# A change to a kernel

A Trainium2 kernel in raw Bass. Each change is traced through the code before it is run; then its result is given, and at the end why.

## The inputs

From the reference program:

~~~python
kernel_name = 'mk_perceiver_d4_seqx_r4_9edc8f'
~~~

The reference program's inputs, by name, type and shape:

~~~text
x: float32 [64, 32, 256]
ctx_1024: float32 [64, 257, 256]
fside_1x1xSxS2_0: float32 [1, 1, 32, 257]
mask_BxS2_ik0: int32 [64, 257]
mask_Bx1x1xS2_bf1: bool [64, 1, 1, 257]
L0_xattn_Wq_c: float32 [256, 256]
L0_xattn_bq_c: float32 [256]
L0_xattn_Wk_s: float32 [256, 256]
L0_xattn_bk_s: float32 [256]
L0_xattn_Wv_s: float32 [256, 256]
L0_xattn_bv_s: float32 [256]
L0_xattn_Wq_s: float32 [256, 256]
L0_xattn_bq_s: float32 [256]
L0_xattn_Wk_c: float32 [256, 256]
L0_xattn_bk_c: float32 [256]
L0_xattn_Wv_c: float32 [256, 256]
L0_xattn_bv_c: float32 [256]
L0_xattn_Wg: float32 [256, 512]
L0_xattn_bg: float32 [256]
L0_attn_w_q: float32 [256, 256]
L0_attn_w_k: float32 [256, 256]
L0_attn_w_v: float32 [256, 256]
L0_attn_w_o: float32 [256, 256]
L0_attn_b_o: float32 [256]
L0_ffn_ln_scale: float32 [256]
L0_ffn_ln_bias: float32 [256]
L0_ffn_attn_w: float32 [256, 256]
L0_ffn_attn_b: float32 [256]
L0_ffn_gate_w: float32 [8, 256]
L0_ffn_w1: float32 [8, 256, 1024]
L0_ffn_b1: float32 [8, 1024]
L0_ffn_w2: float32 [8, 1024, 256]
L0_ffn_b2: float32 [8, 256]
L0_ffn_next_w: float32 [256, 256]
L0_ffn_next_b: float32 [256]
L1_xattn_Wq: float32 [256, 256]
L1_xattn_bq: float32 [256]
L1_xattn_Wk: float32 [256, 256]
L1_xattn_bk: float32 [256]
L1_xattn_Wv: float32 [256, 256]
L1_xattn_bv: float32 [256]
L1_xattn_Wo: float32 [256, 256]
L1_xattn_bo: float32 [256]
L1_attn_Wq: float32 [512, 256]
L1_attn_bq: float32 [512]
L1_attn_Wk: float32 [512, 256]
L1_attn_bk: float32 [512]
L1_attn_Wv: float32 [512, 256]
L1_attn_bv: float32 [512]
L1_attn_Wo: float32 [256, 512]
L1_attn_bo: float32 [256]
L1_ffn_gamma: float32 [256]
L1_ffn_beta: float32 [256]
L1_ffn_w_q: float32 [2048, 256]
L1_ffn_keys: float32 [8, 64, 2, 128]
L1_ffn_key_in: float32 [4096, 256]
L1_ffn_key_out: float32 [4096, 256]
L2_xattn_Wq: float32 [256, 256]
L2_xattn_bq: float32 [256]
L2_xattn_Wk: float32 [256, 256]
L2_xattn_bk: float32 [256]
L2_xattn_Wv: float32 [256, 256]
L2_xattn_bv: float32 [256]
L2_xattn_Wo: float32 [256, 256]
L2_xattn_bo: float32 [256]
L2_attn_q_w: float32 [256, 256]
L2_attn_q_b: float32 [256]
L2_attn_k_w: float32 [256, 256]
L2_attn_k_b: float32 [256]
L2_attn_v_w: float32 [256, 256]
L2_attn_v_b: float32 [256]
L2_attn_o_w: float32 [256, 256]
L2_attn_o_b: float32 [256]
L2_ffn_router_w: float32 [8, 256]
L2_ffn_experts_bias: float32 [8]
L2_ffn_w1: float32 [8, 256, 512]
L2_ffn_w3: float32 [8, 256, 512]
L2_ffn_w2: float32 [8, 512, 256]
L2_ffn_sw1: float32 [1, 256, 512]
L2_ffn_sw3: float32 [1, 256, 512]
L2_ffn_sw2: float32 [1, 512, 256]
L3_xattn_Wq: float32 [256, 16, 16]
L3_xattn_Wk: float32 [256, 16, 16]
L3_xattn_Wv: float32 [256, 16, 16]
L3_xattn_Wo: float32 [16, 16, 256]
L3_attn_W_kqv: float32 [256, 768]
L3_attn_b_kqv: float32 [768]
L3_attn_W_proj: float32 [256, 256]
L3_attn_b_proj: float32 [256]
L3_attn_slopes: float32 [16]
L3_ffn_router_w: float32 [8, 256]
L3_ffn_router_bias: float32 [8]
L3_ffn_sw1: float32 [256, 512]
L3_ffn_sw3: float32 [256, 512]
L3_ffn_sw2: float32 [512, 256]
L3_ffn_ew1: float32 [8, 256, 256]
L3_ffn_ew2: float32 [8, 256, 256]
~~~

## The kernel

This version passes the check below. Parts that the changes do not touch are left out, as marked.

~~~python
from contextlib import ExitStack
import numpy as np
import concourse.bass as bass
from concourse import mybir
from concourse.alu_op_type import AluOpType as ALU
ACT = mybir.ActivationFunctionType
F32 = mybir.dt.float32
BF16 = mybir.dt.bfloat16
I32 = mybir.dt.int32
U8 = mybir.dt.uint8
U32 = mybir.dt.uint32
X = mybir.AxisListType.X
# ... lines 13 to 16 left out
S = 32
KEYS = 257
T = B * S
NT = T // P
# ... lines 21 to 62 left out
    where, at = {}, 0
# ... lines 64 to 68 left out
class Core:
    def __init__(self, nc, inputs, x_sb, const, where, packs):
# ... lines 71 to 74 left out
        self.rows_flat = nc.dram_tensor("rows_by_expert", (REGION_BLOCKS * P, ROW), F32, kind="Internal").ap()
        self.rows_by_expert = self.rows_flat.rearrange("(b p) d -> b p d", p=P)
        self.y_by_choice = nc.dram_tensor("y_by_choice", (DUMP + ROUTED_BLOCKS * P, D), F32, kind="Internal").ap()
        self.rows_cleared = nc.alloc_semaphore("rows_cleared")
    def table(self, name, rows=P):
        at, n = self.where[name]
# ... lines 81 to 107 left out
    engine.nop(nofuse=True)
# ... lines 109 to 113 left out
def after(engine, sem, count, alone=False):
# ... lines 115 to 120 left out
def staged_tiles(engine, turn, count=NT, first=1):
# ... lines 122 to 141 left out
def self_attention(core, tag, rope=False, alibi=False):
# ... lines 143 to 147 left out
    with ExitStack() as ctx:
        def sb(name, shape, dt=F32):
            return ctx.enter_context(nc.sbuf_tensor(f"{tag}_{name}", shape, dt))
        def ps(name, shape):
            return ctx.enter_context(nc.psum_tensor(f"{tag}_{name}", shape, F32))
# ... lines 153 to 234 left out
        def _(pe):
# ... lines 236 to 250 left out
            def turn_rows(i):
                if there(i, -1):
                    pe.wait_ge(s["ctx_normed"], i)
                    after(pe, s["xnT_ready"], i + XA if there(i, XA - 1) else NT)
                if there(i, XA):
                    pe.wait_ge(s["xn_ready"], i + XA + 1)
                    after(pe, s["xnT_ready"], i + XA)
                    after(pe, s["ctxT_ready"], i - 1)
                    for c in range(C):
                        last = nc.tensor.transpose(ps_t[:, 0, c, :], xn[:, c * P:c * P + P], ident)
                if there(i, -1):
                    after(pe, s["ctxT_ready"], i - 1)
                    rows = mixed[:].rearrange("p r g d -> p (r g d)")
                    for c in range(C):
                        last = nc.tensor.transpose(ps_t[:, 1, c, :], rows[:, c * P:c * P + P], ident)
                last.then_inc(s["turned"], 1)
# ... lines 267 to 318 left out
            def turn(i, par):
# ... lines 320 to 325 left out
                if there(i, -1) or there(i, XA):
                    turn_rows(i)
# ... lines 328 to 486 left out
def cross_attention(core, tag, mask=None, mask_type=None):
# ... lines 488 to 490 left out
    with ExitStack() as ctx:
        def sb(name, shape, dt=F32):
            return ctx.enter_context(nc.sbuf_tensor(f"{tag}_{name}", shape, dt))
        def ps(name, shape):
            return ctx.enter_context(nc.psum_tensor(f"{tag}_{name}", shape, F32))
# ... lines 496 to 978 left out
def complex_attention(core, tag):
# ... lines 980 to 984 left out
    with ExitStack() as ctx:
        def sb(name, shape, dt=F32):
            return ctx.enter_context(nc.sbuf_tensor(f"{tag}_{name}", shape, dt))
        def ps(name, shape):
            return ctx.enter_context(nc.psum_tensor(f"{tag}_{name}", shape, F32))
# ... lines 990 to 1240 left out
def gated_cross_attention(core, tag):
# ... lines 1242 to 1244 left out
    with ExitStack() as ctx:
        def sb(name, shape, dt=F32):
            return ctx.enter_context(nc.sbuf_tensor(f"{tag}_{name}", shape, dt))
        def ps(name):
            return ctx.enter_context(nc.psum_tensor(f"{tag}_{name}", [P, 512], F32))
# ... lines 1250 to 1676 left out
def fixed_experts_ffn(core, tag):
# ... lines 1678 to 1680 left out
    U = NT // E
    N = U * P
    w = "L0_ffn_"
    with ExitStack() as ctx:
        def sb(name, shape, dt=F32):
            return ctx.enter_context(nc.sbuf_tensor(f"{tag}_{name}", shape, dt))
        def ps(name, shape):
            return ctx.enter_context(nc.psum_tensor(f"{tag}_{name}", shape, F32))
# ... lines 1689 to 1703 left out
        flatT, xn2T, xaT = sb("flatT", [P, C, N]), sb("xn2T", [P, C, N]), sb("xaT", [P, C, N])
        hT = sb("hT", [P, HC, N])
        eoT = sb("eoT", [P, C, N])
        y = sb("y", [P, U, D])
        ps_t, ps_a = ps("ps_t", [P, 4, P]), ps("ps_a", [P, C, N])
        ps_h = ps("ps_h", [P, HC // 2, 2, N])
        ps_e, ps_y = ps("ps_e", [P, C, N]), ps("ps_y", [P, U, D])
# ... lines 1711 to 1907 left out
def normed_features(core, tag, xnT_all, router=None, prefetch=None):
    nc = core.nc
    E = 8
    with ExitStack() as ctx:
        def sb(name, shape, dt=F32):
            return ctx.enter_context(nc.sbuf_tensor(f"{tag}_{name}", shape, dt))
        def ps(name, shape):
            return ctx.enter_context(nc.psum_tensor(f"{tag}_{name}", shape, F32))
        s = semaphores(nc, tag, """stats_ready mean_ready var_ready rstd_ready xn_ready weights_loaded
            xn_turned xnT_ready bank_read logits_ready logits_kept""")
# ... lines 1918 to 1920 left out
        if router:
            weights, bias_row, kind, gates = router
# ... lines 1923 to 1951 left out
        def _(pe):
# ... lines 1953 to 1960 left out
            def router_logits(slot, i):
                if router:
                    after(pe, s["logits_kept"], i - 1)
# ... lines 1964 to 1970 left out
        def _(act):
# ... lines 1972 to 1977 left out
            def keep_logits(slot, i):
                if router:
                    act.wait_ge(s["logits_ready"], i + 1)
                    nc.scalar.copy(logits[:, i, :], ps_r[:, slot]).then_inc(s["logits_kept"], 1)
            tiles_led(act, keep_xnT, keep_logits)
            if router and kind == "sigmoid":
                act.wait_ge(s["logits_kept"], NT)
                nc.scalar.activation(e[:], logits[:], ACT.Exp, scale=-1.0).then_inc(then["exp_ready"], 1)
            if router and kind == "softmax":
# ... lines 1987 to 1989 left out
        def _(dve):
# ... lines 1991 to 2008 left out
            dve.wait_ge(s["logits_kept"], NT)
            chosen = logits
            if kind == "sigmoid":
# ... lines 2012 to 2025 left out
                last = nc.vector.tensor_tensor(one_hot[:, k], place_f[:, :, k].unsqueeze(2).broadcast_to([P, NT, E]),
                                               core.table("iota")[:, 0:E].unsqueeze(1).broadcast_to([P, NT, E]),
                                               ALU.is_equal)
            step(last, "hot")
            if kind == "softmax":
                step(nc.vector.memset(weigh[:, :, 0], 1.0), "ones")
                step(nc.vector.tensor_tensor(weigh[:, :, 1], top[:, :, 1], top[:, :, 0], ALU.subtract), "gap")
                dve.wait_ge(then["exps"], 1)
            else:
                for k in range(2):
                    step(nc.vector.tensor_tensor(gates[:, :, 0:E], one_hot[:, k], sig[:], ALU.mult),
                         f"picked_{k + 1}")
                    step(nc.vector.tensor_reduce(weigh[:, :, k], gates[:, :, 0:E], X, ALU.add), f"weigh_{k + 1}")
            step(nc.vector.tensor_tensor(total[:], weigh[:, :, 0], weigh[:, :, 1], ALU.add), "total")
            if kind == "sigmoid":
                step(nc.vector.tensor_scalar(enough[:], total[:], 1e-9, None, ALU.is_gt), "enough")
                step(nc.vector.tensor_scalar(total[:], total[:], 1e-9, None, ALU.add), "total_plus")
            step(nc.vector.reciprocal(total[:], total[:]), "inverse")
            step(nc.vector.tensor_tensor(share[:], weigh[:], total[:].unsqueeze(2).broadcast_to([P, NT, 2]),
                                         ALU.mult), "share")
            if kind == "sigmoid":
                step(nc.vector.tensor_scalar(share[:], share[:], 0.5, None, ALU.subtract), "shifted")
                step(nc.vector.tensor_tensor(share[:], share[:], enough[:].unsqueeze(2).broadcast_to([P, NT, 2]),
                                             ALU.mult), "masked")
                step(nc.vector.tensor_scalar(share[:], share[:], 0.5, None, ALU.add), "shared")
            for k in range(2):
                last = nc.vector.tensor_tensor(one_hot[:, k], one_hot[:, k],
                                               share[:, :, k].unsqueeze(2).broadcast_to([P, NT, E]), ALU.mult)
            step(last, "weighed")
            nc.vector.tensor_tensor(gates[:, :, 0:E], one_hot[:, 0], one_hot[:, 1], ALU.add)
            nc.vector.memset(gates[:, :, E], 1.0)
ROUTED_BLOCKS = (2 * T + 8 * (P - 1)) // P
EXPERT_BLOCKS = T // P
REGION_BLOCKS = 8 * EXPERT_BLOCKS + 8
ROW = D + 2
DUMP = 2 * T
class BlockWeights:
    def __init__(self, core, ctx, tag, count, hidden, names, swiglu):
        nc = core.nc
        self.count, self.hidden, self.swiglu, self.ups = count, hidden, swiglu, 2 if swiglu else 1
        self.loaded = nc.alloc_semaphore(f"{tag}_loaded")
        self.up = ctx.enter_context(nc.sbuf_tensor(f"{tag}_w_up", [P, count, self.ups, C, hidden], F32))
        self.down = ctx.enter_context(nc.sbuf_tensor(f"{tag}_w_down", [P, count, hidden // P, D], F32))
        self.views = [core.inputs[k].rearrange("e (c p) n -> e p c n", p=P) for k in names]
        self.all_loaded = 16 * (self.ups + 1) * count
    def load(self, sp, first):
        for e in range(self.count):
            for k in range(self.ups):
                sp.dma_start(self.up[:, e, k], self.views[k][first + e]).then_inc(self.loaded, 16)
            sp.dma_start(self.down[:, e], self.views[self.ups][first + e]).then_inc(self.loaded, 16)
def sorted_experts_ffn(core, tag, router, routed, shared, trailing, out=None):
    nc = core.nc
    E = 8
    RB = ROUTED_BLOCKS
    RING = 4
    GT = 4
    NG = NT // GT
    weights_name, bias_name, kind = router
    order = ([("shared", i) for i in range(NT - trailing)] + [("routed", b) for b in range(RB)]
             + [("shared", i) for i in range(NT - trailing, NT)])
    N = len(order)
    FIRST = NT - trailing
# ... lines 2088 to 2093 stand in the diff
        def ps(name, shape):
            return ctx.enter_context(nc.psum_tensor(f"{tag}_{name}", shape, F32))
        s = semaphores(nc, tag, """stats_ready mean_ready var_ready rstd_ready xn_ready weights_loaded
            xn_turned xnT_ready logits_ready logits_kept tokens_named first_named
            chosen_ready ranked positions_ready experts_ready blocks_ready dump_ready scattered
            turned xsT_ready gate_up_ready up_ready activated hidden_ready hidden_turned hiddenT_ready
            down_ready y_ready home_named home_ready first_added combined x_stored""")
        rows_loaded = [nc.alloc_semaphore(f"{tag}_rows_loaded{k}") for k in range(RING)]
        y_stored = [nc.alloc_semaphore(f"{tag}_y_stored{k}") for k in range(RING)]
        y_loaded = [nc.alloc_semaphore(f"{tag}_y_loaded{k}") for k in range(NG)]
        then = semaphores(nc, tag + "g", """exp_ready one_plus sigmoid_ready chosen_by top_ready place_ready
            placed hot cleared chosen counted ranks picked placed_at
            counts counts_rounded counts_whole blocks_whole blocks_counted block_ends
            block_starts offsets limits expert_past expert_sum expert_capped expert_hot picked_block block_sum
            block_at picked_limit limit_sum slot_scaled slot_row past_limit
            ones gap exps weigh_1 weigh_2 total enough total_plus inverse share shifted masked shared""")
        wr = BlockWeights(core, ctx, tag + "r", E, *routed[1:])
        ws = BlockWeights(core, ctx, tag + "s", 1, *shared[1:])
        rows_by_expert, y_by_choice = core.rows_by_expert, core.y_by_choice
        HMAX = max(wr.hidden, ws.hidden)
        stats, mean, rstd = sb("stats", [P, NT, 6]), sb("mean", [P, NT, 2]), sb("rstd", [P, NT])
        xn_all = sb("xn_all", [P, NT, ROW])
        xs = sb("xs", [P, RING, ROW])
        xsT = sb("xsT", [P, 2, C, P])
        xnT = sb("xnT", [P, KEPT, C, P])
        hidden = sb("hidden", [P, 2, HMAX])
        hiddenT = sb("hiddenT", [P, 2, HMAX // P, P])
        y = sb("y", [P, RING, D])
        if wr.swiglu:
            chosen_y = wr.up[:].rearrange("p e a c n -> p (e a c n)")[:, 0:NT * 2 * D].rearrange(
                "p (i k d) -> p i k d", i=NT, k=2)
        else:
            chosen_y = sb("chosen_y", [P, NT, 2, D])
        rw, rb = sb("rw", [P, C, E]), sb("rb", [P, E])
        logits, by, e = sb("logits", [P, NT, E]), sb("by", [P, NT, E]), sb("e", [P, NT, E])
        sig, picked = sb("sig", [P, NT, E]), sb("picked", [P, 2, GT, E])
        top, place = sb("top", [P, NT, E]), sb("place", [P, NT, E], U32)
        place_f = sb("place_f", [P, NT, 2])
        weigh, share = sb("weigh", [P, NT, 2]), sb("share", [P, NT, 2])
        one_hot = sb("one_hot", [P, 2, NT, E])
        total, enough = sb("total", [P, NT]), sb("enough", [P, NT])
        chosen_in, earlier_in = sb("chosen_in", [P, NT, E]), sb("earlier_in", [P, NT + 1, E])
        rank = sb("rank", [P, GT, E])
        position = sb("position", [P, 2, NT])
        position_u = sb("position_u", [P, 2, NT], U32)
        counts, rounded = sb("counts", [P, E]), sb("rounded", [P, E])
        counts_i, blocks_i = sb("counts_i", [P, E], I32), sb("blocks_i", [P, E], I32)
        blocks, ends, starts = sb("blocks", [P, E]), sb("ends", [P, E]), sb("starts", [P, E])
        offset, limit = sb("offset", [P, E]), sb("limit", [P, E])
        past, expert_hot = sb("past", [P, RB, E]), sb("expert_hot", [P, RB, E])
        expert_of, expert_i = sb("expert_of", [P, RB]), sb("expert_i", [P, RB], I32)
        block_at, block_i = sb("block_at", [P, RB]), sb("block_i", [P, RB], I32)
        limit_at, slot, dump = sb("limit_at", [P, RB]), sb("slot", [P, RB]), sb("dump", [P, RB])
        filled = sb("filled", [P, RB])
        home, home_u = sb("home", [P, RB]), sb("home_u", [P, RB], U32)
        ps_x, ps_g, ps_u = ps("ps_x", [P, 2, 512]), ps("ps_g", [P, 512]), ps("ps_u", [P, 512])
        ps_h, ps_d, ps_l, ps_r = ps("ps_h", [P, 512]), ps("ps_d", [P, 512]), ps("ps_l", [P, 512]), ps("ps_r", [P, 512])
        ps_logits = [ps_l, ps_d]
        COUNTS = slice(NT * E, NT * E + E)
        ident = core.table("ident")
        block = ctx.enter_context(nc.Block())
        def tiles(g):
# ... lines 2156 to 2162 left out
        turned_blocks = [n for n in range(N) if not is_kept(n)]
# ... lines 2164 to 2232 left out
        def _(pe):
# ... lines 2234 to 2239 left out
            def router_logits(i):
                after(pe, s["logits_kept"], i - 1)
                pe.wait_ge(s["xnT_ready"], i + 1)
                for c in range(C):
                    last = nc.tensor.matmul(ps_logits[i % 2][:, 0:E], normed_rowsT(i)[:, c, :], rw[:, c, :], start=(c == 0),
                                            stop=(c == C - 1))
                last.then_inc(s["logits_ready"], 1)
            def ranks(g):
                pe.wait_ge(s["chosen_ready"], g + 1)
                after(pe, then["ranks"], g)
                at = slice(g * GT * E, (g + 1) * GT * E)
                nc.tensor.matmul(ps_r[:, at], core.table("earlier"),
                                 chosen_in[:, tiles(g), :].rearrange("p t e -> p (t e)"), start=True, stop=False)
                last = nc.tensor.matmul(ps_r[:, at], core.table("ones"),
                                        earlier_in[:, tiles(g), :].rearrange("p t e -> p (t e)"), start=False, stop=True)
                if g == NG - 1:
                    last = nc.tensor.matmul(ps_r[:, COUNTS], core.table("ones"), earlier_in[:, NT, :], start=True,
                                            stop=True)
                last.then_inc(s["ranked"], 1)
            def turn_rows(n):
                if is_kept(n):
                    return
                which, i = order[n]
                m = turned_by(n)
                if which == "routed":
                    pe.wait_ge(rows_loaded[i % RING], 16 * (i // RING + 1))
                    rows = xs[:, i % RING, :]
                else:
                    rows = xn_all[:, i, :]
                if m > 1:
                    pe.wait_ge(s["xsT_ready"], m - 1)
                else:
                    pe.wait_ge(s["xnT_ready"], NT)
                for c in range(C):
                    last = nc.tensor.transpose(ps_x[:, m % 2, c * P:c * P + P], rows[:, c * P:c * P + P], ident)
                last.then_inc(s["turned"], 1)
            def expert_of_block(n):
                if not is_routed(n):
                    return slice(0, 1)
                if order[n][1] == 0:
                    pe.wait_ge(s["experts_ready"], 1)
                    pe.wait_ge(wr.loaded, wr.all_loaded)
                k = order[n][1]
                return bass.ds(pe.value_load(expert_i[0:1, k:k + 1], min_val=0, max_val=E - 1), 1)
            def up(n, at):
                w = weights_of(n)
                if n == 0:
                    pe.wait_ge(ws.loaded, ws.all_loaded)
                if is_kept(n):
                    pe.wait_ge(s["xnT_ready"], order[n][1] + 1)
                else:
                    pe.wait_ge(s["xsT_ready"], turned_by(n) + 1)
                after(pe, s["hidden_ready"], n)
                for a, dst in enumerate((ps_g, ps_u)[:w.ups]):
                    for c in range(C):
                        last = nc.tensor.matmul(dst[:, 0:w.hidden], rowsT(n)[:, c, :],
                                                w.up[:, at, a, c, :].rearrange("p e n -> p (e n)"),
                                                start=(c == 0), stop=(c == C - 1))
                    last.then_inc(s["gate_up_ready" if a == 0 else "up_ready"], 1)
            def turn_hidden(n):
                pe.wait_ge(s["hidden_ready"], n + 1)
                after(pe, s["hiddenT_ready"], n)
                for hc in range(weights_of(n).hidden // P):
                    last = nc.tensor.transpose(ps_h[:, hc * P:hc * P + P], hidden[:, n % 2, hc * P:hc * P + P], ident)
                last.then_inc(s["hidden_turned"], 1)
            def down(n, at):
# ... lines 2306 to 2340 stand in the diff
        @block.scalar
        def _(act):
            def keep_xnT(i):
                act.wait_ge(s["xn_turned"], i + 1)
                after(act, s["logits_ready"], i - 1)
                nc.scalar.copy(normed_rowsT(i).rearrange("p c n -> p (c n)"), ps_x[:, i % 2, 0:D]).then_inc(
                    s["xnT_ready"], 1)
            def keep_logits(i):
                act.wait_ge(s["logits_ready"], i + 1)
                nc.scalar.copy(logits[:, i, :], ps_logits[i % 2][:, 0:E]).then_inc(s["logits_kept"], 1)
                if kind == "sigmoid" and i % GT == GT - 1:
                    act.wait_ge(s["logits_kept"], i + 1)
                    nc.scalar.activation(e[:, tiles(i // GT)], logits[:, tiles(i // GT)], ACT.Exp, scale=-1.0).then_inc(
                        then["exp_ready"], 1)
            def keep_rowsT(n):
                if is_kept(n):
                    return
                m = turned_by(n)
                act.wait_ge(s["turned"], m + 1)
                if m > 1:
                    read = turned_blocks[m - 2] + 1
                    act.wait_ge(s["gate_up_ready"], read)
                    act.wait_ge(s["up_ready"], swiglu_blocks(read))
                else:
                    act.wait_ge(s["logits_ready"], NT)
                nc.scalar.copy(xsT[:, m % 2].rearrange("p c n -> p (c n)"), ps_x[:, m % 2, 0:D]).then_inc(
                    s["xsT_ready"], 1)
            def activate(n):
                w = weights_of(n)
                act.wait_ge(s["gate_up_ready"], n + 1)
                after(act, s["hidden_turned"], n - 1)
                rows = hidden[:, n % 2, 0:w.hidden]
                if w.swiglu:
                    nc.scalar.activation(rows, ps_g[:, 0:w.hidden], ACT.Silu).then_inc(s["activated"], 1)
                else:
                    nc.scalar.activation(rows, ps_g[:, 0:w.hidden], ACT.Gelu).then_inc(s["hidden_ready"], 1)
            for i in range(NT):
# ... lines 2378 to 2390 stand in the diff
        def _(dve):
            def step(ins, name, n=1):
                ins.then_inc(then[name], 1)
                wait(dve, then[name], n)
            def stats_of(g):
                for i in range(GT * g, GT * g + GT):
                    nc.vector.bn_stats(stats[:, i, :], core.x[:, i, :]).then_inc(s["stats_ready"], 1)
                for i in range(GT * g, GT * g + GT):
                    dve.wait_ge(s["stats_ready"], i + 1)
                    nc.vector.bn_aggr(mean[:, i, :], stats[:, i, :]).then_inc(s["mean_ready"], 1)
            def normed_tiles(g):
                wait(dve, s["rstd_ready"], g + 1)
                for i in range(GT * g, GT * g + GT):
                    nc.vector.tensor_scalar(xn_all[:, i, 0:D], core.x[:, i, :], mean[:, i, 0:1], rstd[:, i:i + 1],
                                            ALU.subtract, ALU.mult).then_inc(s["xn_ready"], 1)
            chosen = sig if kind == "sigmoid" else logits
            def best_two(g):
                at, n = tiles(g), g + 1
                dve.wait_ge(s["weights_loaded"], 32)
                dve.wait_ge(s["logits_kept"], GT * n)
                if kind == "sigmoid":
                    dve.wait_ge(then["exp_ready"], n)
                    step(nc.vector.tensor_scalar(e[:, at], e[:, at], 1.0, None, ALU.add), "one_plus", n)
                    step(nc.vector.reciprocal(sig[:, at], e[:, at]), "sigmoid_ready", n)
                step(nc.vector.tensor_tensor(by[:, at], chosen[:, at], rb[:].unsqueeze(1).broadcast_to([P, GT, E]),
                                             ALU.add), "chosen_by", n)
                for t in range(GT * g, GT * g + GT):
                    last = nc.vector.max(top[:, t, :], by[:, t, :])
                step(last, "top_ready", n)
                for t in range(GT * g, GT * g + GT):
                    last = nc.vector.max_index(place[:, t, :], top[:, t, :], by[:, t, :])
                step(last, "place_ready", n)
                step(nc.vector.tensor_copy(place_f[:, at], place[:, at, 0:2]), "placed", n)
                for k in range(2):
                    last = nc.vector.tensor_tensor(one_hot[:, k, at],
                                                   place_f[:, at, k].unsqueeze(2).broadcast_to([P, GT, E]),
                                                   core.table("iota")[:, 0:E].unsqueeze(1).broadcast_to([P, GT, E]),
                                                   ALU.is_equal)
                step(last, "hot", n)
                step(nc.vector.tensor_tensor(chosen_in[:, at], one_hot[:, 0, at], one_hot[:, 1, at], ALU.add), "chosen", n)
                for t in range(GT * g, GT * g + GT):
                    last = nc.vector.tensor_tensor(earlier_in[:, t + 1], earlier_in[:, t], chosen_in[:, t], ALU.add)
                    if t % GT < GT - 1:
                        step(last, "counted", t + 1 - g)
                last.then_inc(s["chosen_ready"], 1)
                nc.vector.tensor_copy(xn_all[:, at, D], place_f[:, at, 0]).then_inc(s["first_named"], 1)
            def positions(g):
                at, n = tiles(g), g + 1
                dve.wait_ge(s["ranked"], n)
                if g == NG - 1:
                    step(nc.vector.tensor_copy(counts[:], ps_r[:, COUNTS]), "counts")
                step(nc.vector.tensor_tensor(rank[:], ps_r[:, g * GT * E:(g + 1) * GT * E].rearrange(
                    "p (t e) -> p t e", t=GT), core.table("expert_rows").unsqueeze(1).broadcast_to([P, GT, E]),
                                             ALU.add), "ranks", n)
                step(nc.vector.tensor_tensor(picked[:], one_hot[:, :, at],
                                             rank[:].unsqueeze(1).broadcast_to([P, 2, GT, E]), ALU.mult), "picked", n)
                step(nc.vector.tensor_reduce(position[:, :, at], picked[:], X, ALU.add), "placed_at", n)
                nc.vector.tensor_copy(position_u[:, :, at], position[:, :, at]).then_inc(s["positions_ready"], 1)
            def by_block(t):
                return t[:].unsqueeze(1).broadcast_to([P, RB, E])
            def block_table():
                step(nc.vector.tensor_scalar(rounded[:], counts[:], float(P - 1), None, ALU.add), "counts_rounded")
# ... lines 2453 to 2485 left out
            def weigh_chosen():
                if kind == "softmax":
# ... lines 2488 to 2496 left out
            def shares():
                if kind == "softmax":
                    dve.wait_ge(then["exps"], 1)
                step(nc.vector.tensor_tensor(total[:], weigh[:, :, 0], weigh[:, :, 1], ALU.add), "total")
                if kind == "sigmoid":
                    step(nc.vector.tensor_scalar(enough[:], total[:], 1e-9, None, ALU.is_gt), "enough")
                    step(nc.vector.tensor_scalar(total[:], total[:], 1e-9, None, ALU.add), "total_plus")
                step(nc.vector.reciprocal(total[:], total[:]), "inverse")
                step(nc.vector.tensor_tensor(share[:], weigh[:], total[:].unsqueeze(2).broadcast_to([P, NT, 2]),
                                             ALU.mult), "share")
                if kind == "sigmoid":
                    step(nc.vector.tensor_scalar(share[:], share[:], 0.5, None, ALU.subtract), "shifted")
                    step(nc.vector.tensor_tensor(share[:], share[:], enough[:].unsqueeze(2).broadcast_to([P, NT, 2]),
                                                 ALU.mult), "masked")
                    step(nc.vector.tensor_scalar(share[:], share[:], 0.5, None, ALU.add), "shared")
            def name_home(b):
                dve.wait_ge(rows_loaded[b % RING], 16 * (b // RING + 1))
                nc.vector.scalar_tensor_tensor(home[:, b:b + 1], xs[:, b % RING, D:D + 1], expert_of[:, b:b + 1],
                                               xs[:, b % RING, D + 1:D + 2], ALU.not_equal, ALU.add).then_inc(
                                                   s["home_named"], 1)
            def dump_empty(b):
                if b == 0:
                    dve.wait_ge(s["dump_ready"], 1)
                dve.wait_ge(s["home_named"], b + 1)
                nc.vector.scalar_tensor_tensor(home_u[:, b:b + 1], home[:, b:b + 1], filled[:, b:b + 1],
                                               dump[:, b:b + 1], ALU.mult, ALU.add).then_inc(s["home_ready"], 1)
            def gate_hidden(n):
                w = weights_of(n)
                if w.swiglu:
                    dve.wait_ge(s["activated"], swiglu_blocks(n + 1))
                    dve.wait_ge(s["up_ready"], swiglu_blocks(n + 1))
                    nc.vector.tensor_tensor(hidden[:, n % 2, 0:w.hidden], hidden[:, n % 2, 0:w.hidden],
                                            ps_u[:, 0:w.hidden], ALU.mult).then_inc(s["hidden_ready"], 1)
            def keep_hiddenT(n):
                w = weights_of(n)
                dve.wait_ge(s["hidden_turned"], n + 1)
                after(dve, s["down_ready"], n - 1)
                nc.vector.tensor_copy(hiddenT[:, n % 2, 0:w.hidden // P].rearrange("p h n -> p (h n)"),
                                      ps_h[:, 0:w.hidden]).then_inc(s["hiddenT_ready"], 1)
            def keep_y(n, merged):
                which, i = order[n]
                dve.wait_ge(s["down_ready"], n + 1)
                if which == "shared":
                    after(dve, s["combined"], merged)
                    nc.vector.tensor_tensor(core.x[:, i, :], ps_d[:, 0:D], core.x[:, i, :], ALU.add).then_inc(
                        s["y_ready"], 1)
                else:
                    after(dve, y_stored[i % RING], 16 * (i // RING))
                    nc.vector.tensor_copy(y[:, i % RING, :], ps_d[:, 0:D]).then_inc(s["y_ready"], 1)
            def combine(i, n):
                dve.wait_ge(s["y_ready"], n - 1)
                dve.wait_ge(y_loaded[i // GT], 16)
                nc.vector.scalar_tensor_tensor(core.x[:, i, :], chosen_y[:, i, 0, :], share[:, i, 0:1], core.x[:, i, :],
                                               ALU.mult, ALU.add).then_inc(s["first_added"], 1)
                dve.wait_ge(s["first_added"], i + 1)
                nc.vector.scalar_tensor_tensor(core.x[:, i, :], chosen_y[:, i, 1, :], share[:, i, 1:2], core.x[:, i, :],
                                               ALU.mult, ALU.add).then_inc(s["combined"], 1)
            step(nc.vector.memset(earlier_in[:, 0], 0.0), "cleared")
            nc.vector.tensor_copy(xn_all[:, :, D + 1], core.table("twice_token")).then_inc(s["tokens_named"], 1)
            stats_of(0)
            stats_of(1)
            normed_tiles(0)
            stats_of(2)
            normed_tiles(1)
            stats_of(3)
# ... lines 2562 to 2572 stand in the diff
                if n:
                    keep_hiddenT(n - 1)
                if n > 1:
# ... lines 2576 to 2592 stand in the diff
            keep_hiddenT(N - 1)
            keep_y(N - 2, NT)
            keep_y(N - 1, NT)
PH = 8
NK = 64
K8 = 8
EN = PH * K8
def product_key_ffn(core, tag):
    nc = core.nc
    with ExitStack() as whole:
        def keep(name, shape, dt=F32):
            return whole.enter_context(nc.sbuf_tensor(f"{tag}_{name}", shape, dt))
        xnT_all = keep("xnT_all", [P, C, T])
        norm_scale, norm_bias = keep("norm_scale", [P, C]), keep("norm_bias", [P, C])
        folded = keep("folded", [P, C, 2 * PH * NK])
        key_in, key_out = keep("key_in", [P, C, NK // 2, P]), keep("key_out", [P, NK // 2, D])
        units_loaded = nc.alloc_semaphore(f"{tag}_units_loaded")
        normed_and_folded(core, tag + "n", xnT_all, folded, norm_scale, norm_bias, key_in, key_out, units_loaded)
        chosen_units(core, tag + "u", xnT_all, folded, norm_scale, norm_bias, key_in, key_out, units_loaded)
def normed_and_folded(core, tag, xnT_all, folded, norm_scale, norm_bias, key_in, key_out, units_loaded):
    nc = core.nc
    QUADS = NT // 4
    with ExitStack() as ctx:
        def sb(name, shape, dt=F32):
            return ctx.enter_context(nc.sbuf_tensor(f"{tag}_{name}", shape, dt))
        def ps(name, shape):
            return ctx.enter_context(nc.psum_tensor(f"{tag}_{name}", shape, F32))
        s = semaphores(nc, tag, """xn_ready xn_turned bank_read
            keys_loaded gains_loaded folded_ready over_ready over_mean over_var over_rstd scale_ready shift_ready
            bias_ready""")
        w_q, keys = sb("w_q", [P, 2 * PH, D]), sb("keys", [P, 2 * PH, NK])
        gamma, beta = sb("gamma", [P, C]), sb("beta", [P, C])
        mean, rstd = core.next_mean, core.next_rstd
        over, over_mean, over_rstd = sb("over", [P, C, QUADS, 6]), sb("over_mean", [P, C, 2]), sb("over_rstd", [P, C])
        shift = sb("shift", [P, C])
        xn = sb("xn", [P, 4, D])
        ps_t = ps("ps_t", [P, 4, 512])[:, :, 0:C * P].rearrange("p k (c n) -> p k c n", c=C)
        ps_f = ps("ps_f", [P, C, 2 * PH * NK])
        ident = core.table("ident")
        block = ctx.enter_context(nc.Block())
        @block.sync
        def _(sp):
            w_q_rows = core.inputs["L1_ffn_w_q"].rearrange("(a p) d -> p a d", p=P)
            sp.dma_start(keys[:], core.inputs["L1_ffn_keys_by_dim"]).then_inc(s["keys_loaded"], 16)
            sp.dma_start(w_q[:], w_q_rows).then_inc(s["keys_loaded"], 16)
            sp.dma_start(gamma[:], core.inputs["L1_ffn_gamma_col"]).then_inc(s["gains_loaded"], 16)
            sp.dma_start(beta[:], core.inputs["L1_ffn_beta_col"]).then_inc(s["gains_loaded"], 16)
            sp.dma_start(key_in[:], core.inputs["L1_ffn_key_in_by_expert"].rearrange("(c p) j m -> p c j m", p=P)
                         ).then_inc(units_loaded, 16)
            sp.dma_start(key_out[:], core.inputs["L1_ffn_key_out_by_expert"]).then_inc(units_loaded, 16)
            core.load_packs(sp)
        @block.gpsimd
        def _(pool):
            wait(pool, s["over_mean"], C)
            nc.gpsimd.tensor_scalar(over_mean[:, :, 1], over_mean[:, :, 1], EPS, None, ALU.add).then_inc(
                s["over_var"], 1)
            pool.wait_ge(s["over_var"], 1)
            nc.gpsimd.tensor_tensor(over_rstd[:], over_mean[:, :, 1],
                                    core.table("minus_half").broadcast_to([P, C]), ALU.pow).then_inc(s["over_rstd"], 1)
        @block.tensor
        def _(pe):
            for i in range(NT):
# ... lines 2655 to 2698 left out
def chosen_units(core, tag, xnT_all, folded, norm_scale, norm_bias, key_in, key_out, units_loaded):
# ... lines 2700 to 2705 left out
    with ExitStack() as ctx:
        def sb(name, shape, dt=F32):
            return ctx.enter_context(nc.sbuf_tensor(f"{tag}_{name}", shape, dt))
        def ps(name, shape):
            return ctx.enter_context(nc.psum_tensor(f"{tag}_{name}", shape, F32))
# ... lines 2711 to 3034 left out
def packed(d):
    where, used = {}, set()
    for tag, items in PACKS.items():
        at, arrays, where[tag] = 0, [], {}
        for key, kind, name in items:
            a = d[name]
            used.add(name)
            if kind == "matrix":
                a = a.reshape(-1, P, a.shape[1]).transpose(1, 0, 2)
            elif kind == "column":
                a = a.reshape(-1, P).T
            elif kind == "row":
                a = np.broadcast_to(a, (P, a.shape[0]))
            elif kind == "rows":
# ... lines 3049 to 3052 left out
            rows = d[name].shape[0] if kind == "rows" else P
# ... lines 3054 to 3070 left out
        core = Core(nc, inputs, x_sb, const, where, packs)
        core.next_mean = ctx.enter_context(nc.sbuf_tensor("next_mean", [P, NT, 1], F32))
        core.next_rstd = ctx.enter_context(nc.sbuf_tensor("next_rstd", [P, NT, 1], F32))
# ... lines 3074 to 3085 left out
def sublayer(core, n, out):
# ... lines 3087 to 3102 left out
    if n == 8:
        sorted_experts_ffn(core, "l2f", ("L2_ffn_router", "L2_ffn_experts_bias", "softmax"),
# ... lines 3105 to 3114 left out
def laid_out(inputs):
# ... lines 3116 to 3178 left out
    for items in PACKS.values():
        for key, kind, name in items:
# ... lines 3181 to 3184 left out
def kernel(**inputs):
# ... lines 3186 to 3190 left out
    for name, a in arrays.items():
        fed[f"in_{name}_dram"] = a
        aps[name] = nc.dram_tensor(f"in_{name}_dram", a.shape, mybir.dt.from_np(a.dtype), kind="ExternalInput").ap()
    out = nc.dram_tensor("out_0_dram", (T, D), F32, kind="ExternalOutput").ap()
# ... lines 3195 to 3197 left out
~~~

## The check

Each version is built for the chip and then run in the instruction-level simulator with its race detector on. The run must end, and the outputs must be finite and agree with the reference within bounds. A version can fail by a data race, a semaphore race, a deadlock, NaN or inf, wrong values, a read of memory that it has not written, or a refusal by the build. The simulator fills memory that was never written with NaN and refuses most reads of bytes that still belong to an earlier tile.

## Change 1, to the kernel above

~~~diff
--- before.py
+++ after.py
@@ -2088,6 +2088,7 @@
     MERGE = FIRST + RB + 3
     PER = 3
     KEPT = 12 if routed[-1] else NT
+    LED = {8: 0, 13: 1} if kind == "softmax" else {13: 0, 14: 1}
     with ExitStack() as ctx:
         def sb(name, shape, dt=F32):
             return ctx.enter_context(nc.sbuf_tensor(f"{tag}_{name}", shape, dt))
@@ -2306,35 +2307,41 @@
                 w = weights_of(n)
                 HC = w.hidden // P
                 pe.wait_ge(s["hiddenT_ready"], n + 1)
+                if n == 0:
+                    pe.wait_ge(s["logits_kept"], NT)
                 after(pe, s["y_ready"], n)
                 for hc in range(HC):
                     last = nc.tensor.matmul(ps_d[:, 0:D], hiddenT[:, n % 2, hc, :],
                                             w.down[:, at, hc, :].rearrange("p e n -> p (e n)"),
                                             start=(hc == 0), stop=(hc == HC - 1))
                 last.then_inc(s["down_ready"], 1)
+            at = {}
+            def begin(n):
+                at[n] = expert_of_block(n)
+                up(n, at[n])
+                if n:
+                    turn_hidden(n - 1)
             pe.wait_ge(s["weights_loaded"], 32)
             for i in range(NT):
                 turn_xn(i)
                 if i:
                     router_logits(i - 1)
+                if i in LED:
+                    begin(LED[i])
                 if i == 10:
                     ranks(0)
                 if i == NT - 1:
                     ranks(1)
             router_logits(NT - 1)
-            turn_rows(0)
-            at = {}
             for n in range(N):
-                at[n] = expert_of_block(n)
-                up(n, at[n])
-                if n:
-                    turn_hidden(n - 1)
+                if n >= len(LED):
+                    begin(n)
                 if n + 1 < N:
                     turn_rows(n + 1)
                 if n > 1:
                     down(n - 2, at[n - 2])
-                if n < 2:
-                    ranks(n + 2)
+                if n in (2, 3):
+                    ranks(n)
             turn_hidden(N - 1)
             down(N - 2, at[N - 2])
             down(N - 1, at[N - 1])
@@ -2378,13 +2385,15 @@
                 keep_xnT(i)
                 if i:
                     keep_logits(i - 1)
+                if i in LED:
+                    activate(LED[i])
             keep_logits(NT - 1)
-            keep_rowsT(0)
             for n in range(N):
-                activate(n)
+                if n >= len(LED):
+                    activate(n)
                 if n + 1 < N:
                     keep_rowsT(n + 1)
-                if n == 4 and kind == "softmax":
+                if n == 6 and kind == "softmax":
                     act.wait_ge(then["gap"], 1)
                     nc.scalar.activation(weigh[:, :, 1], weigh[:, :, 1], ACT.Exp).then_inc(then["exps"], 1)
         @block.vector
@@ -2562,11 +2571,17 @@
             normed_tiles(2)
             best_two(0)
             normed_tiles(3)
+            if kind == "softmax":
+                gate_hidden(0)
             positions(0)
             best_two(1)
+            if kind != "softmax":
+                gate_hidden(0)
+            gate_hidden(1)
+            keep_hiddenT(0)
             positions(1)
             best_two(2)
-            for n in range(N):
+            for n in range(len(LED), N):
                 gate_hidden(n)
                 if is_routed(n):
                     name_home(order[n][1])
@@ -2576,17 +2591,17 @@
                     keep_y(n - 2, merged_by(n))
                 if is_routed(n):
                     dump_empty(order[n][1])
-                if n < 2:
-                    positions(n + 2)
-                if n == 0:
+                if n in (2, 3):
+                    positions(n)
+                if n == 2:
                     best_two(3)
-                if n == 2:
+                if n == 4:
                     block_table()
                     block_rows()
-                if n == 3:
+                if n == 5:
                     empty_slots()
                     weigh_chosen()
-                if n == 5:
+                if n == 7:
                     shares()
                 for i in range(merged_by(n), merged_by(n + 1)):
                     combine(i, n)
~~~

### Trace

1. Hunks in order.
 - `LED` is new: softmax {8: 0, 13: 1}, otherwise {13: 0, 14: 1}.
 - `down` gains `pe.wait_ge(s["logits_kept"], NT)` at n == 0, guarding ps_d.
 - PE: `begin(n)` (expert slice, `up`, `turn_hidden(n - 1)`) runs for blocks 0 and 1 inside the tile loop. It touches ps_g, ps_u, ps_h. `turn_rows(0)` goes. `ranks(2)` and `ranks(3)` move from n = 0, 1 to n = 2, 3.
 - ACT: `activate(0)` and `activate(1)` run inside the tile loop, `keep_rowsT(0)` goes, and the softmax Exp moves from n == 4 to 6.
 - DVE prologue: `gate_hidden(0)`, `gate_hidden(1)` and `keep_hiddenT(0)` come early, and the loop starts at 2.
 - DVE loop: positions go to n = 2, 3, best_two(3) to 2, block_table to 4, empty_slots and weigh_chosen to 5, shares to 7.

2. Sizes. stats_of(0..3) with GT = 4 gives NT = 16 and NG = 4. PSUM: ps_x takes 2 banks, and ps_g, ps_u, ps_h, ps_d, ps_l, ps_r one each, 8 in all. Nothing new is allocated.

3. Softmax PE order, assuming a swiglu shared expert (the harder case). i = 8: `turn_xn(8)`, `router_logits(7)`, `begin(0)`. `up(0)` waits for ws.loaded and xnT_ready ≥ 1, and `after(..., 0)` is taken as no wait. ACT at i = 8 has done `keep_xnT(8)` and `keep_logits(7)`, then `activate(0)` waits gate_up_ready ≥ 1. This matches PE's order. SP's issue place for ws is left out.

4. Can `begin(1)` at i = 13 hang? `up(1)` waits hidden_ready ≥ 1, from DVE's `gate_hidden(0)`. DVE before that: best_two(0) needs logits_kept 4, and normed_tiles(3) needs statistics only. `gate_hidden(0)` needs activated 1 and up_ready 1, both from i = 8. No item needs PE past i = 13, so the wait is met. ps_g is free too: hidden_ready 1 follows `activate(0)`'s read, and DVE itself read ps_u.

5. `positions(0)` needs ranked 1, from PE at i = 10, which needs chosen_ready 1 from best_two(0). best_two(1) needs logits_kept 8. `gate_hidden(1)` needs `activate(1)`, placed at ACT i = 13. That waits gate_up_ready 2 and writes hidden slot 1, which is free. `keep_hiddenT(0)` needs hidden_turned 1, issued in `begin(1)` after hidden_ready 1. `positions(1)` needs `ranks(1)` at i = 15, which needs chosen_ready 2 and then["ranks"] ≥ 1; both come earlier on DVE. The prologue has no cycle.

6. Sigmoid variant: `ranks(0)` at i = 10 feeds `positions(0)`, then best_two(1) wants logits_kept 8 and exp_ready 2. `gate_hidden(0)` comes after these and is needed by `begin(1)` at i = 14; its own producers sit at i = 13. If the expert is Gelu, ACT raises hidden_ready itself and the gate calls do nothing. Both forms close.

7. Does early work collide with logits in ps_d? Odd tiles use `ps_logits[1]` = ps_d up to tile 15. Earlier, `activate(0)` followed all of ACT's logits copies, so hiddenT_ready implied they were finished. That implication is lost. The new wait logits_kept ≥ 16 before `down(0)` restores it, and `down(0)` is issued only at PE n = 2, after `router_logits(15)`. ACT raises logits_kept on the copies themselves. The bank is ordered.

8. ps_h: `turn_hidden(0)` is the first write; `turn_hidden(1)` in `begin(2)` waits hiddenT_ready ≥ 1, after DVE's read. hiddenT slot 0 is next written by `keep_hiddenT(2)`, with down_ready ≥ 1. hidden slot 0 is rewritten by `activate(2)`, with hidden_turned ≥ 1. Each reuse has its wait.

9. ps_x and xsT after `turn_rows(0)` is gone: for kept blocks it returned at once. Block 0 is shared tile 0 provided FIRST > 0, inside KEPT's 12 or 16. The first turned blocks still wait xnT_ready ≥ 16 for ps_x, and ACT waits logits_ready ≥ 16 before overwriting xsT. `up(0)` and `up(1)` read xnT tiles 0 and 1, with xnT_ready 1 and 2. `is_kept` and `normed_rowsT` are left out; under this reading the slots do not alias.

10. First loop trips. PE n = 0, 1: only `turn_rows(1)`, `turn_rows(2)`, both kept if FIRST ≥ 3. PE n = 2: `begin(2)` (hidden_ready 2 from `gate_hidden(1)`), `down(0)`, `ranks(2)` (chosen_ready 3 from best_two(2), then["ranks"] 2 from positions(1)). DVE n = 2: gate 2, hiddenT 1, `keep_y(0)`, `positions(2)`, best_two(3) with logits_kept 16. PE n = 3: `down(1)`, then `ranks(3)` waits chosen_ready 4 and then["ranks"] 3, met by DVE n = 2, none of which needs PE n = 3. DVE n = 3: `keep_y(1)`, `positions(3)` with COUNTS. Order and step counts remain 1, 2, 3, 4.

11. Does the two-trip delay of block_table starve routed work? On DVE it follows `keep_y(2)`, so it needs `down(2)` at PE n = 4, which follows `turn_rows(5)`. If block 5 were routed, `turn_rows(5)` would wait rows_loaded, which presumably needs block_rows, and a cycle would form. So FIRST ≥ 6 is required; before it was ≥ 4. `trailing` is left out. MERGE = FIRST + RB + 3 with PER = 3 suggests, if the merges end inside the loop, 3·(trailing − 3) ≥ 16, so trailing ≥ 9 and FIRST ≤ 7. The margin may be small, but 6 or 7 works.

12. Test FIRST = 6. `turn_rows(6)` at PE n = 5 needs positions(3) (DVE n = 3) and block_rows (DVE n = 4), both reachable. `empty_slots` at n = 5 precedes `dump_empty(0)` at n = 6. Exp on ACT n = 6 waits gap from DVE n = 5, which needs `down(3)` at PE n = 5. shares at DVE n = 7 waits exps; ACT issues it after `keep_rowsT(7)`, whose rows depend on loads rather than on shares. Combines begin near FIRST + 42, long after shares. No cycle.

13. `keep_y(0)` writes core.x tile 0 after its statistics and normalisation on DVE, with down_ready descending from xn. The values are unchanged. `at` is a dict filled by `begin` before `down` reads it; blocks 0 and 1 get `slice(0, 1)` with no register load.

14. Weighing: the riskiest new access is `down(0)` into ps_d, closed by the logits_kept ≥ NT wait. What remains open is the hidden `trailing`, where a small FIRST would deadlock, and SP's order for ws. The printed lines show no fault, so the forecast is a pass.

Verdict before the run: it passes the check (chance of passing: 82 in 100).

### Result

The version passed the check.

## Why change 1 passed

A near version failed with a data race:

~~~text
PsumBankConflict: PSUM bank conflict (core 0): Activation READ(l2f_ps_d) and the earlier PE WRITE(l2f_ps_d) both use PSUM bank 5, partitions 0-31, and nothing orders them: the earlier instruction is PE instruction #18537 and engine Activation is only synchronized with PE instructions through #18526.
Prior Instruction I-15836 :  PE Matmult out=[dt.float32@l2f_ps_d_set:[[512, 128], [1, 256]]] in=[dt.float32@l2fs_w_down_set+512:[[1024, 128], [1, 256]], dt.float32@l2f_hiddenT_set+256:[[1024, 128], [1, 128]]] start_tensor_calc=False stop_tensor_calc=False tile_size=(128, 128) tile_position=(0, 0) 
[cut]
~~~

From that version to this one:

~~~diff
--- before.py
+++ after.py
@@ -2308,4 +2308,6 @@
                 HC = w.hidden // P
                 pe.wait_ge(s["hiddenT_ready"], n + 1)
+                if n == 0:
+                    pe.wait_ge(s["logits_kept"], NT)
                 after(pe, s["y_ready"], n)
                 for hc in range(HC):
~~~

In `down(0)`, `ps_d` is both the output bank and `ps_logits[1]`, which holds the router logits of odd tiles up to tile 15. Before the change ACT ran `activate(0)` after `keep_logits(NT - 1)`, so `hiddenT_ready` ≥ 1 implied that every logits copy was finished. Now `activate(0)` runs at i = 8 (softmax), and that chain says nothing about later copies. The other waits fall short too: `up(2)` needs `hidden_ready` 2, which reaches back only to `activate(1)` at ACT's i = 13, and `router_logits(15)` asks for 14 kept copies and `xnT_ready` 16. Nothing there covers `keep_logits(15)`.

The added `pe.wait_ge(s["logits_kept"], NT)` covers it, because each copy increments `logits_kept` itself. The near version lacks only this wait, and its run reports an Activation READ against the earlier PE WRITE in `l2f_ps_d`, bank 5. The matmult reads `l2fs_w_down_set+512` and `l2f_hiddenT_set+256`: with rows of 1024, that is hc = 2 of slot 0 of a shared block, likely `down(0)`; the ACT read is likely `keep_logits(15)`. The message supplies the rule that unordered uses of one bank and quadrant by two engines conflict, and the Trainium skill's PSUM page says that on the chip such uses collide when they come at the same time. The pass itself settles nothing about the chip.

The trace in hindsight. Step 7 decided it: it found the implication lost when `activate(0)` moved ahead, and closed it with the new wait. The near version's message confirms that risk. Step 9 rests on the left-out `is_kept` and `normed_rowsT`. Step 11 guesses `trailing` from `MERGE` and `PER`. Step 3 leaves SP's order for `ws` open. The pass shows that none of these hangs or races in the version run, but does not reveal the value of `trailing`. The sigmoid path of step 6 is not shown by any printed call of `sorted_experts_ffn`; the printed one passes "softmax".

To carry over. When work that writes a shared PSUM bank has its producers moved ahead of another engine's reads of that bank, check whether the old ordering came only from the producers' place in that engine's queue, and find the explicit wait that now covers the last read.
